# A change to a kernel

A Trainium2 kernel in raw Bass for eight cores. Each change is traced through the code before it is run; then its result is given, and at the end why.

## The inputs

From the reference program:

~~~python
kernel_name = 'mk_seq_postln_d1_jaxref_2048_6a10a5'
~~~

The reference program's inputs, by name, type and shape, before any split over the cores:

~~~text
L0_attn_x: float32 [8, 2048, 2048]
L0_attn_nu_log: float32 [256]
L0_attn_theta_log: float32 [256]
L0_attn_B_re: float32 [256, 2048]
L0_attn_B_im: float32 [256, 2048]
L0_attn_C_re: float32 [2048, 256]
L0_attn_C_im: float32 [2048, 256]
L0_attn_D: float32 [2048]
L0_ffn_norm_w: float32 [2048]
L0_ffn_w_gv: float32 [16384, 2048]
L0_ffn_w_out: float32 [2048, 8192]
~~~

## The kernel

This version passes the check below. Parts that the changes do not touch are left out, as marked.

~~~python
import numpy as np
import ml_dtypes
import concourse.bass as bass
import concourse.mybir as mybir
from concourse.bass_utils import run_bass_kernel_spmd
F32 = mybir.dt.float32
BF16 = mybir.dt.bfloat16
F16 = mybir.dt.float16
F8 = mybir.dt.float8e4
I32 = mybir.dt.int32
AF = mybir.ActivationFunctionType
OP = mybir.AluOpType
AX = mybir.AxisListType
D = 2048
T = 2048
NS = 256
OH = 8192
UN = OH // 128
# ... lines 19 to 21 left out
TWO_PI = 6.283185307179586
RND = 1536.0
# ... lines 24 to 31 stand in the diff
        self.known, self.at, self.n, self.sem = known, {}, {}, {}
    def did(self, sem, *event):
        self.n[sem] = self.n.get(sem, 0) + 1
        if event:
            self.at[event] = (sem, self.n[sem])
        return self.sem[sem], 1
    def landed(self, sem, *event):
        self.n[sem] = self.n.get(sem, 0) + 16
        if event:
            self.at[event] = (sem, self.n[sem])
        return self.sem[sem], 16
    def when(self, *event):
        sem, value = ("vec", 1) if self.known is None else self.known[event]
        return self.sem[sem], value
    def own(self, sem):
        return self.sem[sem], self.n[sem]
def build_program(known=None):
    nc = bass.Bass("TRN2", target_bir_lowering=False)
    C = Count(known)
    did, landed, when, own = C.did, C.landed, C.when, C.own
    x_h = nc.dram_tensor("x", [T, D], F32, kind="ExternalInput").ap()
    B_h = nc.dram_tensor("B", [128, 16, 512], F32, kind="ExternalInput").ap()
    C_h = nc.dram_tensor("C", [128, 4, D], F32, kind="ExternalInput").ap()
    nul_h = nc.dram_tensor("nul", [128, 2], F32, kind="ExternalInput").ap()
# ... lines 56 to 63 stand in the diff
    ones_h = nc.inline_tensor(np.ones((128, 128), np.float32), "ones").ap()
# ... lines 65 to 71 stand in the diff
    arena = nc.alloc_sbuf_tensor("arena", [128, WORDS], F32)
    ps = nc.alloc_psum_tensor("ps", [128, 4096], F32)
    def f32(at, n):
        return arena[:, at:at + n]
    def f16(at, n):
        return arena[:, at:at + n // 2].bitcast(F16)
    def b16(at, n):
        return arena[:, at:at + n // 2].bitcast(BF16)
    def f8(at, n):
        return arena[:, at:at + n // 4].bitcast(F8)
    def bank(k):
# ... lines 83 to 93 stand in the diff
    wtot = col(82)
    stat = [col(108 + 24 * k, 24) for k in range(2)]
# ... lines 96 to 110 left out
    XR = [f32(at, 2048) for at in (24576, 26624, 28672, 30720)]
    cosT = [f32(32768 + nh * 1024, 512) for nh in range(2)]
    sinT = [f32(32768 + nh * 1024 + 512, 512) for nh in range(2)]
    H = b16(34816, 2048).rearrange("p (s t) -> p s t", s=4)
    t1, t2, t3, t4 = (f32(35840 + 512 * k, 512) for k in range(4))
# ... lines 116 to 122 stand in the diff
        return f16(op_at(o, u), 4096)
    BB = [b16(op_at(3, 1), 4096).rearrange("p (a n) -> p a n", a=8),
          b16(op_at(2, 1), 4096).rearrange("p (a n) -> p a n", a=8)]
    QUAD = {(0, 0): 0, (0, 1): 3, (1, 0): 1, (1, 1): 2}
    SX11, SX12, SX21, SS1, SS2 = (f16(28672 + 512 * k, 1024) for k in range(5))
    SX22 = [f16(28672 + 512 * (5 + k), 1024) for k in range(2)]
    SS4 = [f16(28672 + 512 * (7 + k), 1024) for k in range(2)]
    RAW = [f32(33280 + 1024 * k, 1024) for k in range(3)]
    SGN = [f16(36352 + 512 * k, 1024) for k in range(2)]
    dqrep = f32(37376, 2048)
    MX, MN = b16(39424, 2048), b16(40448, 2048)
# ... lines 134 to 144 stand in the diff
    Z = [f32(36864 + 2048 * k, 2048) for k in range(4)]
    TF = [f32(45056, 2048), f32(43008, 2048)]
    HR = [arena[:, 47616 + 1024 * k:47616 + 1024 * (k + 1)] for k in range(3)]
# ... lines 148 to 166 stand in the diff
        s.dma_start(out=c_id, in_=id_h[:]).then_inc(*landed("d_const"))
        s.dma_start(out=c_idh, in_=idh_h[:]).then_inc(*landed("d_const"))
        s.dma_start(out=c_idb, in_=idb_h[:]).then_inc(*landed("d_const"))
        s.dma_start(out=c_ones, in_=ones_h[:]).then_inc(*landed("d_const", "const"))
        s.dma_start(out=iota, in_=iota_h[:]).then_inc(*landed("d_iota", "iota"))
        for i in range(4):
            s.dma_start(out=XR[i], in_=x_h[i * 128:(i + 1) * 128, :]).then_inc(*landed(f"d_xa{i}", "x", 0, i))
# ... lines 174 to 230 stand in the diff
        for i in range(3, 7):
            s.wait_ge(*when("q2", i - 3))
            hrload(i)
        s.wait_ge(*when("am2t", 1))
        for i in range(4):
            s.dma_start(out=Z[i], in_=x1sp[i]).then_inc(*landed(f"d_z{i}", "z1", 0, i))
        for n in range(32):
            c, kq, du = n // 8, n % 8 // 2, n % 2
            if n % 8 == 4 and c:
                for i in range(4):
                    s.wait_ge(*when("out", c - 1, i))
                    s.dma_start(out=Z[i], in_=x1sp[c * 4 + i]).then_inc(*landed(f"d_z{i}", "z1", c, i))
# ... lines 243 to 248 stand in the diff
                    hrload(i)
        for i in range(4):
            for half in range(2):
                s.wait_ge(*when("fin" if half == 0 else "finb", 3, i))
                s.dma_start(out=out_h[(12 + i) * 128:(13 + i) * 128, half * 1024:(half + 1) * 1024],
                            in_=Z[i][:, half * 1024:(half + 1) * 1024]).then_inc(*landed("d_oh", "oh"))
# ... lines 255 to 257 left out
    def pool_program(g):
        for k in range(2):
            g.dma_start(out=BB[k], in_=B_h[:, 8 * k:8 * k + 8, :]).then_inc(*landed(f"d_b{k}", "b", k))
        g.dma_start(out=CB, in_=C_h[:]).then_inc(*landed("d_c", "c"))
        g.wait_ge(*when("rep"))
        g.tensor_scalar(DR, DR, 1.0, None, OP.add).then_inc(*did("pool", "dr"))
        for c in range(NC):
# ... lines 265 to 268 left out
            for i in range(4):
                k = c * 4 + i
                g.wait_ge(*when("x1", c, i))
                g.dma_start(out=x1sp[k], in_=XR[i]).then_inc(*landed(f"d_st{i}", "x1st", c, i))
# ... lines 273 to 277 left out
                if c + 1 < NC and i:
# ... lines 279 to 281 left out
                    g.dma_start(out=XR[i - 1], in_=x_h[r0:r0 + 128, :]).then_inc(
                        *landed(f"d_xb{i - 1}", "x", c + 1, i - 1))
            if c + 1 < NC:
                g.wait_ge(*when("x1st", c, 3))
                g.wait_ge(*own("pool"))
# ... lines 287 to 324 stand in the diff
                k = c * 4 + i
                g.dma_start(out=out_h[k * 128:(k + 1) * 128, :], in_=Z[i]).then_inc(
                    *landed(f"d_out{i}", "out", c, i))
    def act_program(a):
        abs_at = [0]
# ... lines 330 to 336 stand in the diff
            a.wait_ge(*when("xt", c, i, g))
            if c and i == 0 and g == 0:
# ... lines 339 to 342 left out
        def q_evict(c, i, kh):
# ... lines 344 to 347 left out
            a.activation(operand(QUAD[kh, h], u).rearrange("p (a t) -> p a t", a=8)[:, :, i * 128:(i + 1) * 128],
                         bank(6 + kh).bitcast(F16).rearrange("p (a t) -> p a t", a=8), AF.Copy,
                         bias=-RND).then_inc(*did("act", "qe", c, i, kh))
# ... lines 351 to 355 left out
        a.activation(pA, nul, AF.Abs).then_inc(*did("act"))
# ... lines 357 to 372 left out
            a.activation(cosT[nh] if which == 0 else sinT[nh], t3, AF.Sin, scale=-TWO_PI).then_inc(
                *did("act", "trig", k))
# ... lines 375 to 403 stand in the diff
        for c in range(NC):
            a.wait_ge(*when("rep_mm", c))
# ... lines 406 to 411 left out
        abs_sum(NABS)
        def sign(j, qd):
            if j >= UN:
                return
            n = 4 * j + qd
            dst = (SX11, SX12, SX21, SX22[j % 2])[qd]
            a.wait_ge(*when("w", n))
            if n == 0:
                a.wait_ge(*when("th"))
                a.wait_ge(*when("hn", 3, 3))
            if qd == 0 and j:
                a.wait_ge(*when("mm", j - 1, 1))
                a.wait_ge(*when("S3", j - 1))
            elif qd == 1 and j:
                a.wait_ge(*when("mm", j - 1, 2))
                a.wait_ge(*when("S4", j - 1))
            elif qd == 2 and j:
                a.wait_ge(*when("mm", j - 1, 7))
            elif qd == 3 and j >= 2:
                a.wait_ge(*when("mm", j - 2, 4))
            a.activation(dst, RAW[n % 3], AF.Sign, bias=nth).then_inc(*did("act"))
# ... lines 433 to 460 stand in the diff
            if j < UN:
                a.wait_ge(*when("mm", j, 1))
                if j >= 2:
                    a.wait_ge(*when("h2", j - 2, 0))
# ... lines 465 to 498 stand in the diff
            a.activation(HR[i % 3].bitcast(F16), TF[i % 2 if i < 4 else 0], AF.Copy, bias=RND).then_inc(*did("act", "rd", i))
        def root2(c, i):
            a.wait_ge(*when("var2", c, i))
            a.activation(sq2[i], sq2[i], AF.Sqrt).then_inc(*did("act", "root2", c, i))
        def final(c, i):
            a.wait_ge(*when("nm", c, i))
            z_ = Z[i] if c < 3 else Z[i][:, 0:1024]
            a.activation(z_, z_, AF.Identity, bias=nm2[i], scale=rc2[i]).then_inc(*did("act", "fin", c, i))
# ... lines 507 to 530 left out
    def pe_program(t):
        def x_transpose(c, i):
            t.wait_ge(*when("x", c, i))
            for g in range(4):
# ... lines 535 to 537 left out
                for k in range(4):
                    at = (4 * g + k) * 128
                    r = t.transpose(bank(4 + g % 2)[:, k * 128:(k + 1) * 128], XR[i][:, at:at + 128], c_id)
                r.then_inc(*did("pe", "xt", c, i, g))
        def q_transpose(c, i):
            t.wait_ge(*when("q", c, i))
            k0 = c * 4 + i
            for kh in range(2):
                if k0:
                    t.wait_ge(*when("qe", (k0 - 1) // 4, (k0 - 1) % 4, kh))
                for k in range(8):
                    at = (8 * kh + k) * 128
# ... lines 550 to 600 left out
        def gv(j, p):
            dst = pair({1: j % 2, 3: j % 2, 5: j % 2, 6: j % 2, 2: 2, 4: 3, 7: 3}[p])
# ... lines 603 to 607 left out
            r.then_inc(*did("pe", "mm", j, p))
# ... lines 609 to 611 left out
        for j in range(UN + 1):
# ... lines 613 to 637 left out
            if j == 22:
                t.wait_ge(*when("osum"))
                t.matmul(pair(3)[:, 0:1], c_ones, wtot, start=True, stop=True).then_inc(*did("pe", "otot"))
                t.wait_ge(*when("thw"))
# ... lines 642 to 646 left out
        t.wait_ge(*when("c11", UN - 1))
# ... lines 648 to 650 left out
        def s2mm(c):
            t.wait_ge(*when("diag2", c))
            if c == 0:
                t.wait_ge(*when("g12", UN - 2))
            t.matmul(bank(0) if c == 0 else bank(4), c_ones, DG, start=True, stop=True).then_inc(
                *did("pe", "s2mm", c))
        def om(n, p):
# ... lines 658 to 666 stand in the diff
        t.wait_ge(*when("c21", UN - 1))
        for k in range(12):
            r = t.transpose(bank(6 + k // 8).bitcast(BF16)[:, k % 8 * 128:(k % 8 + 1) * 128],
                            MX[:, 512 + k * 128:512 + (k + 1) * 128], c_idb)
        r.then_inc(*did("pe", "mxt", 1))
# ... lines 672 to 678 stand in the diff
                    t.wait_ge(*when("g12", UN - 1))
                if n >= 2:
                    t.wait_ge(*when("a12", n - 2))
                om(n, 1)
            if n:
                t.wait_ge(*when("a22a", n - 1))
                om(n - 1, 3)
                t.wait_ge(*when("a22c", n - 1))
                om(n - 1, 4)
            if n == 32:
                break
            if n == 0:
                t.wait_ge(*when("q2", 3))
                om(n, 2)
            t.wait_ge(*when("C2", m, 2))
            t.wait_ge(*when("a11a", n))
            om(n, 6)
            if n:
# ... lines 697 to 700 left out
                om(n, 2)
            t.wait_ge(*when("C2", m, 4))
            if n:
# ... lines 704 to 709 stand in the diff
    def vec_program(v):
        def after():
            v.wait_ge(*own("vec"))
        v.wait_ge(*when("p2"))
        v.tensor_scalar(pB, pB, 1.0, None, OP.add).then_inc(*did("vec", "v1"))
        v.wait_ge(*when("p3"))
        v.tensor_scalar(pA, nul, 0.0, None, OP.max).then_inc(*did("vec"))
        after()
        v.tensor_tensor(pA, pA, pB, OP.add).then_inc(*did("vec", "v3"))
        v.wait_ge(*when("p7"))
        v.tensor_scalar(gam, gam, -1.0, 1.0, OP.mult, OP.add).then_inc(*did("vec"))
        after()
        v.tensor_scalar(gam, gam, 0.0, None, OP.max).then_inc(*did("vec", "v5"))
        v.wait_ge(*when("theta"))
        v.wait_ge(*when("iota"))
        v.tensor_scalar(thl, thl, 1.0 / TWO_PI, None, OP.mult).then_inc(*did("vec"))
        after()
        for k in range(4):
            nh, which = k // 2, k % 2
            after()
            v.tensor_scalar(t1, iota, thl[:, nh:nh + 1], 0.25 if which == 0 else 0.0, OP.mult, OP.add).then_inc(
                *did("vec"))
            after()
            v.tensor_copy(t2.bitcast(I32), t1).then_inc(*did("vec"))
# ... lines 734 to 736 left out
            v.tensor_copy(t3, t2.bitcast(I32)).then_inc(*did("vec"))
            after()
            v.tensor_tensor(t1, t1, t3, OP.subtract).then_inc(*did("vec"))
            after()
            v.scalar_tensor_tensor(t3, t1, 0.5, t1, OP.is_gt, OP.subtract).then_inc(*did("vec", "frac", k))
        def rotate(c, nh):
# ... lines 743 to 751 left out
            v.scalar_tensor_tensor(t1, br, g, co, OP.mult, OP.mult).then_inc(*did("vec"))
            v.wait_ge(*when("bu", c, 2 + nh))
            v.scalar_tensor_tensor(t2, bi, g, si, OP.mult, OP.mult).then_inc(*did("vec"))
            v.scalar_tensor_tensor(t3, br, g, si, OP.mult, OP.mult).then_inc(*did("vec"))
            v.scalar_tensor_tensor(t4, bi, g, co, OP.mult, OP.mult).then_inc(*did("vec"))
            after()
            v.tensor_tensor(t1, t1, t2, OP.add).then_inc(*did("vec"))
            v.tensor_tensor(t3, t3, t4, OP.subtract).then_inc(*did("vec"))
            after()
            v.tensor_tensor_scan(t2, a_col, t1, 0.0 if c == 0 else car(nh, 0), OP.mult, OP.add).then_inc(*did("vec"))
            v.tensor_tensor_scan(t4, a_col, t3, 0.0 if c == 0 else car(nh, 1), OP.mult, OP.add).then_inc(*did("vec"))
            after()
            v.tensor_tensor(t1, t2, co, OP.mult).then_inc(*did("vec"))
            v.tensor_tensor(t3, t4, si, OP.mult).then_inc(*did("vec"))
# ... lines 766 to 768 left out
            v.tensor_tensor(H[:, nh, :], t1, t3, OP.add).then_inc(*did("vec"))
            v.tensor_tensor(car(nh, 0), t1[:, 511:512], t3[:, 511:512], OP.add).then_inc(*did("vec"))
            after()
            v.tensor_tensor(t1, t4, co, OP.mult).then_inc(*did("vec"))
            v.tensor_tensor(t3, t2, si, OP.mult).then_inc(*did("vec"))
            after()
            v.tensor_tensor(H[:, 2 + nh, :], t1, t3, OP.subtract).then_inc(*did("vec"))
            v.tensor_tensor(car(nh, 1), t1[:, 511:512], t3[:, 511:512], OP.subtract).then_inc(*did("vec", "H", c, nh))
        def norm_stats(c, i):
# ... lines 778 to 780 left out
            v.tensor_tensor(XR[i], XR[i], ps[:, 0:2048], OP.add).then_inc(*did("vec", "z", c, i))
# ... lines 782 to 787 left out
            v.tensor_scalar(sq[k][:, 0:1], mv[k][:, 1:2], EPS, None, OP.add).then_inc(*did("vec"))
            after()
            v.scalar_tensor_tensor(sq[k][:, 1:2], sq[k][:, 0:1], EPS, mv[k][:, 1:2], OP.mult, OP.add).then_inc(
                *did("vec", "var", c, i))
        def norm_apply(c, i):
# ... lines 793 to 796 left out
            v.tensor_tensor(rr[k], sq[k][:, 0:1], rc[k][:, 1:2], OP.mult).then_inc(*did("vec"))
            v.tensor_scalar(XR[i], XR[i], mv[k][:, 0:1], rc[k][:, 0:1], OP.subtract, OP.mult).then_inc(
                *did("vec", "x1", c, i))
        def quantise(c, i):
# ... lines 801 to 804 left out
            v.tensor_reduce(mabs[k], HN, AX.X, OP.max, apply_absolute_value=True).then_inc(*did("vec"))
            after()
            v.tensor_scalar(a_i, mabs[k], rr[k], 1e-5, OP.mult, OP.max).then_inc(*did("vec"))
# ... lines 808 to 810 left out
            v.tensor_scalar(sc[k], tmpc[k], rr[k], QB, OP.mult, OP.mult).then_inc(*did("vec"))
# ... lines 812 to 814 left out
            v.tensor_scalar(Q16, HN, sc[k], RND, OP.mult, OP.add).then_inc(*did("vec", "q", c, i))
# ... lines 816 to 839 left out
        for u in range(2):
            Y11, Y21, Y22, Y12 = (operand(o, u) for o in range(4))
            T1, T2, T4 = (operand(o, u) for o in range(4, 7))
            v.tensor_tensor(T1, Y12, Y11, OP.subtract).then_inc(*did("vec"))
            after()
            v.tensor_tensor(T2, Y22, T1, OP.subtract).then_inc(*did("vec"))
            v.tensor_tensor(Y12, Y22, Y12, OP.subtract).then_inc(*did("vec"))
            after()
            v.tensor_tensor(T4, Y21, T2, OP.subtract).then_inc(*did("vec", "T4"))
        v.wait_ge(*when("abs", NABS - 1))
        v.reduce_sum(wtot, slots, axis=AX.X).then_inc(*did("vec", "wsum"))
        v.wait_ge(*when("wtot"))
        v.tensor_scalar(th, bank(7)[:, 0:1], 1.0 / (D * 2.0 * OH), 1e-5, OP.mult, OP.max).then_inc(*did("vec"))
        after()
        v.tensor_scalar(nth, th, -0.5, None, OP.mult).then_inc(*did("vec"))
        after()
        v.tensor_scalar(th, th, 0.5, None, OP.mult).then_inc(*did("vec", "th"))
        after()
        def qadd(j, qd):
# ... lines 859 to 861 left out
            dst = (SX11, SX12, SX21, SX22[j % 2])[qd]
            v.wait_ge(*when("sg", n))
            v.tensor_tensor(dst, dst, SGN[n % 2], OP.add).then_inc(*did("vec", "qa", n))
        def combos(j):
            after()
            if j:
                v.wait_ge(*when("mm", j - 1, 5))
            v.tensor_tensor(SS1, SX21, SX22[j % 2], OP.add).then_inc(*did("vec", "S1", j))
            after()
            if j:
                v.wait_ge(*when("mm", j - 1, 6))
            v.tensor_tensor(SS2, SS1, SX11, OP.subtract).then_inc(*did("vec", "S2", j))
            v.tensor_tensor(SX21, SX11, SX21, OP.subtract).then_inc(*did("vec", "S3", j))
            after()
# ... lines 876 to 889 stand in the diff
            v.tensor_tensor(MN[:, lo:hi], MN[:, lo:hi], H2[:, lo:hi], OP.min).then_inc(*did("vec"))
            after()
            v.tensor_scalar(MN[:, lo:hi], MN[:, lo:hi], -1.0, None, OP.mult).then_inc(*did("vec"))
            after()
            v.tensor_tensor(MX[:, lo:hi], MX[:, lo:hi], MN[:, lo:hi], OP.max).then_inc(*did("vec", "mx2", part))
        qadd(0, 0)
        v.wait_ge(*when("dqr", 3))
        v.tensor_scalar(dqrep, dqrep, th, 1.0 / QB, OP.mult, OP.mult).then_inc(*did("vec"))
        v.tensor_scalar(dqv, am, th, 1.0 / QB, OP.mult, OP.mult).then_inc(*did("vec", "dqv"))
        qadd(0, 1)
        qadd(0, 2)
        for j in range(UN + 1):
            if j:
                v.wait_ge(*when("mm", j - 1, 7))
                v.wait_ge(*when("u", j - 1))
                v.tensor_tensor(BU, BU, pair(3), OP.add).then_inc(*did("vec", "c22", j - 1))
            if j < UN:
# ... lines 907 to 912 stand in the diff
                v.wait_ge(*when("mm", j - 1, 4))
                v.wait_ge(*when("y", j - 1))
                v.tensor_tensor(BY, BY, pair(3), OP.add).then_inc(*did("vec", "c21", j - 1))
# ... lines 916 to 919 left out
                v.tensor_tensor(H2[:, 0:1024], BY, BS1[(j - 1) % 2], OP.mult).then_inc(*did("vec", "h2", j - 1, 0))
            if j == UN:
# ... lines 922 to 927 stand in the diff
                    v.wait_ge(*when("h2st", j - 2, 1))
                v.tensor_tensor(H2[:, 1024:2048], BU, BG, OP.mult).then_inc(*did("vec", "h2", j - 1, 1))
            if j == UN:
# ... lines 931 to 935 left out
                    v.tensor_copy(MX, H2).then_inc(*did("vec"))
                    v.tensor_copy(MN, H2).then_inc(*did("vec", "mxn", j - 1))
                else:
                    v.tensor_tensor(MX, MX, H2, OP.max).then_inc(*did("vec"))
                    v.tensor_tensor(MN, MN, H2, OP.min).then_inc(*did("vec", "mxn", j - 1))
            v.wait_ge(*when("mm", j, 2))
            v.wait_ge(*when("s1", j))
            v.tensor_tensor(BS1[j % 2], BS1[j % 2], pair(2), OP.add).then_inc(*did("vec", "c11", j))
            after()
# ... lines 945 to 950 stand in the diff
                    *did("vec"))
                after()
# ... lines 953 to 960 stand in the diff
            v.wait_ge(*when("mxt", part))
            for where, k, c in tiles:
                v.tensor_reduce(s2c[:, c * 4:c * 4 + 4],
                                bank(where).bitcast(BF16).rearrange("p (k t) -> p k t", k=8)[:, k:k + 4, :],
                                AX.X, OP.max).then_inc(*did("vec", "am2t", part))
            lo, hi = (0, 4) if part == 0 else (4, 16)
            s_, d_, q_ = s2c[:, lo:hi], dq2[:, lo:hi], dqv[:, lo:hi]
            after()
            v.tensor_tensor(d_, s_, q_, OP.mult).then_inc(*did("vec"))
            after()
            v.tensor_scalar(d_, d_, 1e-5, None, OP.max).then_inc(*did("vec"))
# ... lines 972 to 974 left out
            v.tensor_tensor(s_, s_, q_, OP.mult).then_inc(*did("vec"))
            after()
            v.tensor_scalar(s_, s_, QB, None, OP.mult).then_inc(*did("vec"))
            v.tensor_scalar(d_, d_, thw, 0.5 / QB, OP.mult, OP.mult).then_inc(*did("vec"))
# ... lines 979 to 986 left out
        def scale2(i):
            m = i // 4
            v.wait_ge(*when("hr", i))
            if i == 0:
                v.wait_ge(*when("h2st", UN - 1, 0))
                v.wait_ge(*when("h2st", UN - 1, 1))
# ... lines 993 to 1004 left out
        def whole2(i):
            m, g = i // 4, i % 4
            kh, mm = g // 2, (g % 2) * 4
            v.wait_ge(*when("rd", i))
            if m >= 2:
                v.wait_ge(*when("om", 2 * (m - 2) + 1, 4))
            elif m == 0 and g == 0:
                v.wait_ge(*when("mm", UN - 1, 4))
            for h in range(2):
                src = HR[i % 3].bitcast(F16).rearrange("p (j u h t) -> p j u h t", j=4, u=2, h=2)[:, :, :, h, :]
                dst = xs(m % 2, 2 * h + kh).rearrange("p (j u t) -> p j u t", j=8, u=2)[:, mm:mm + 4, :, :]
                v.tensor_scalar(dst, src, -RND, None, OP.add).then_inc(*did("vec", "q2", i))
        def combos2(m, first):
            X11, X12, X21, X22, S1, S2, S4 = (xs(m % 2, o) for o in range(7))
            after()
            if first:
                v.tensor_tensor(S1, X21, X22, OP.add).then_inc(*did("vec", "C2", m, 1))
                after()
                v.tensor_tensor(S2, S1, X11, OP.subtract).then_inc(*did("vec", "C2", m, 2))
            else:
                v.tensor_tensor(S4, X12, S2, OP.subtract).then_inc(*did("vec", "C2", m, 3))
                v.tensor_tensor(X21, X11, X21, OP.subtract).then_inc(*did("vec", "C2", m, 4))
        def acc(n, h, dh):
            at = (n % 2) * 1024 + dh * 512
            return ACC[:, :, h, at:at + 512]
        def take(n, p, bankpair, h, dh, name, first):
            src = pair(bankpair).rearrange("p (u d) -> p u d", u=2)
            v.wait_ge(*when("om", n, p))
            after()
            if first:
                v.tensor_copy(acc(n, h, dh), src).then_inc(*did("vec", name, n))
            else:
                v.tensor_tensor(acc(n, h, dh), acc(n, h, dh), src, OP.add).then_inc(*did("vec", name, n))
        stat2 = [slots[:, 24 * i:24 * i + 24] for i in range(4)]
        def residual(c, du, i):
# ... lines 1040 to 1042 left out
            v.scalar_tensor_tensor(z_, ACC[:, i // 2, i % 2, du * 1024:(du + 1) * 1024], dq2[:, n:n + 1], z_,
                                   OP.mult, OP.add).then_inc(*did("vec", "res", c, du))
# ... lines 1045 to 1051 left out
            v.tensor_scalar(sq2[i], mv2[i][:, 1:2], EPS / 4, None, OP.add).then_inc(*did("vec", "var2", c, i))
# ... lines 1053 to 1144 left out
        def last_apply(i):
            z_ = Z[i][:, 1024:2048]
            after()
            v.tensor_scalar(z_, z_, rc2[i], nm2[i], OP.mult, OP.add).then_inc(*did("vec", "finb", 3, i))
# ... lines 1149 to 1160 left out
    for name, one in zip(SEMS, held):
        C.sem[name] = one.__enter__()
# ... lines 1163 to 1168 left out
    for one in reversed(held):
        one.__exit__(None, None, None)
    return nc, C.at
_CACHE = {}
def kernel(L0_attn_x, L0_attn_nu_log, L0_attn_theta_log, L0_attn_B_re,
           L0_attn_B_im, L0_attn_C_re, L0_attn_C_im, L0_attn_D,
           L0_ffn_norm_w, L0_ffn_w_gv, L0_ffn_w_out):
    x = np.asarray(L0_attn_x)
    BATCH = x.shape[0]
    if "nc" not in _CACHE:
# ... lines 1179 to 1187 stand in the diff
    c = np.ascontiguousarray(c.T.reshape(4, 128, D).transpose(1, 0, 2))
    nul = np.ascontiguousarray(np.asarray(L0_attn_nu_log).reshape(2, 128).T)
    thl = np.ascontiguousarray(np.asarray(L0_attn_theta_log).reshape(2, 128).T)
    Dv = np.ascontiguousarray(np.broadcast_to(np.asarray(L0_attn_D).reshape(1, D), (128, D)))
    nw = np.ascontiguousarray(np.broadcast_to(np.asarray(L0_ffn_norm_w).reshape(1, D), (128, D)))
    in_maps = []
    for bb in range(BATCH):
        in_maps.append({"x": np.ascontiguousarray(x[bb]), "B": b, "C": c, "nul": nul, "thl": thl,
                        "Dv": Dv, "nw": nw, "wg": wg, "wo": wo})
    res = run_bass_kernel_spmd(nc, in_maps, core_ids=list(range(BATCH)))
    out = np.empty((BATCH, T, D), dtype=np.float32)
# ... lines 1199 to 1201 left out
~~~

## The check

Each version is built for the chip and then run in the instruction-level simulator with its race detector on. The run must end, and the outputs must be finite and agree with the reference within bounds. A version can fail by a data race, a semaphore race, a deadlock, NaN or inf, wrong values, a read of memory that it has not written, or a refusal by the build. The simulator fills memory that was never written with NaN and refuses most reads of bytes that still belong to an earlier tile.

## Change 1, to the kernel above

~~~diff
--- before.py
+++ after.py
@@ -24,8 +24,8 @@
 OPS = {1: 0, 2: 1, 3: 2, 7: 3, 5: 4, 6: 5, 4: 6}
 SEMS = ("vec", "act", "pe", "pool", "d_const", "d_rep", "d_iota", "d_b0", "d_b1", "d_c",
         "d_xa0", "d_xa1", "d_xa2", "d_xa3", "d_xb0", "d_xb1", "d_xb2", "d_xb3",
-        "d_st0", "d_st1", "d_st2", "d_st3", "d_abs0", "d_abs1", "d_abs2", "d_w0", "d_w1", "d_w2", "d_wo",
-        "d_h20", "d_h21", "d_wc", "d_wb0", "d_wb1", "d_hr0", "d_hr1", "d_hr2", "d_z0", "d_z1", "d_z2", "d_z3",
+        "d_st0", "d_st1", "d_st2", "d_st3", "d_abs0", "d_abs1", "d_abs2", "d_abs3", "d_abs4", "d_abs5", "d_abs6", "d_w0", "d_w1", "d_w2", "d_wo0", "d_wo1",
+        "d_h20", "d_h21", "d_wc0", "d_wc1", "d_wa0", "d_wa1", "d_wb0", "d_wb1", "d_hr0", "d_hr1", "d_hr2", "d_z0", "d_z1", "d_z2", "d_z3",
         "d_oh", "d_out0", "d_out1", "d_out2", "d_out3")
 class Count:
     def __init__(self, known):
@@ -56,8 +56,8 @@
     thl_h = nc.dram_tensor("thl", [128, 2], F32, kind="ExternalInput").ap()
     Dv_h = nc.dram_tensor("Dv", [128, D], F32, kind="ExternalInput").ap()
     nw_h = nc.dram_tensor("nw", [128, D], F32, kind="ExternalInput").ap()
-    wg_h = nc.dram_tensor("wg", [UN, 128, 4096], F32, kind="ExternalInput").ap()
-    wo_h = nc.dram_tensor("wo", [32, 128, 4096], F32, kind="ExternalInput").ap()
+    wg_h = nc.dram_tensor("wg", [4 * UN, 128, 1024], F32, kind="ExternalInput").ap()
+    wo_h = nc.dram_tensor("wo", [128, 128, 1024], F32, kind="ExternalInput").ap()
     id_h = nc.inline_tensor(np.eye(128, dtype=np.float32), "ident").ap()
     idh_h = nc.inline_tensor(np.eye(128, dtype=np.float16), "identh").ap()
     idb_h = nc.inline_tensor(np.eye(128, dtype=ml_dtypes.bfloat16), "identb").ap()
@@ -65,7 +65,8 @@
     iota_h = nc.inline_tensor(np.tile(np.arange(1, 513, dtype=np.float32), (128, 1)), "iota").ap()
     x1sp = nc.dram_tensor("x1sp", [16, 128, D], F32, kind="Internal").ap()
     h2sp = nc.dram_tensor("h2sp", [NC, 128, UN, 512], BF16, kind="Internal").ap()
-    wcs = nc.dram_tensor("wcs", [4, 2, 128, 8, 3584], F8, kind="Internal").ap()
+    wca = nc.dram_tensor("wca", [4, 2, 128, 8, 2, 768], F8, kind="Internal").ap()
+    wcb = nc.dram_tensor("wcb", [4, 2, 128, 8, 2, 1024], F8, kind="Internal").ap()
     out_h = nc.dram_tensor("out", [T, D], F32, kind="ExternalOutput").ap()
     h2st = h2sp.rearrange("(u h) p j t -> h p u j t", h=2)
     WORDS = 53184
@@ -83,11 +84,11 @@
         return ps[:, k * 512:(k + 1) * 512]
     def pair(k):
         return ps[:, k * 1024:(k + 1) * 1024]
-    KB = 52480
+    KB = 52352
     c_id, c_ones, c_idh, c_idb = f32(KB, 128), f32(KB + 128, 128), f16(KB + 256, 128), b16(KB + 320, 128)
-    slots = f32(KB + 384, 128)
+    slots = f32(KB + 384, 256)
     def col(k, n=1):
-        return arena[:, KB + 512 + k:KB + 512 + k + n]
+        return arena[:, KB + 640 + k:KB + 640 + k + n]
     nul, thl, pA, pB, mag, gam = col(0, 2), col(2, 2), col(4, 2), col(6, 2), col(8, 2), col(10, 2)
     th, nth, thw, nthw = col(14), col(15), col(16), col(17)
     am, dqv, s2c, dq2 = col(18, 16), col(34, 16), col(50, 16), col(66, 16)
@@ -116,7 +117,7 @@
     DR, NW, HN = f32(37888, 2048), f32(39936, 2048), f32(41984, 2048)
     iota = HN[:, 0:512]
     Q16 = f16(44032, 2048)
-    AB = [f32(45056 + 2048 * k, 2048) for k in range(3)]
+    AB = [f32(45056 + 1024 * k, 1024) for k in range(7)]
     def op_at(o, u):
         return o * 4096 + u * 2048
     def operand(o, u):
@@ -134,11 +135,13 @@
     BS1 = [f32(41472 + 1024 * k, 1024) for k in range(2)]
     BY, BU, BG = (f32(43520 + 1024 * k, 1024) for k in range(3))
     H2 = b16(46592, 2048)
-    WRAW = f32(47616, 2048)
-    QW = f16(49664, 2048)
+    WRAW = [f32(47616 + 1024 * k, 1024) for k in range(2)]
+    QW = [f16(49664 + 512 * k, 1024) for k in range(2)]
     SGW = f16(50688, 1024)
-    CMB = f8(51200, 3584)
-    WB = [f8(7168 * k, 28672).rearrange("p (m o n) -> p m o n", m=8, o=7) for k in range(2)]
+    CMB = [f8(51200 + 448 * k, 1792) for k in range(2)]
+    WA = [f8(7168 * k, 12288).rearrange("p (m c o n) -> p m c o n", m=8, c=2, o=3) for k in range(2)]
+    WBB = [f8(7168 * k + 3072, 16384).rearrange("p (m c o n) -> p m c o n", m=8, c=2, o=4) for k in range(2)]
+    MOVA, MOVB = {1: 0, 2: 1, 6: 2}, {3: 0, 7: 1, 5: 2, 4: 3}
     def xs(b, o):
         return f16(14336 + 7168 * b + 1024 * o, 2048)
     ACC = f32(28672, 8192).rearrange("p (u h d) -> p u h d", u=2, h=2)
@@ -148,19 +151,18 @@
     S2R = [f32(50688 + 512 * k, 512) for k in range(2)]
     DG = f32(51712, 512)
     XO = {1: 0, 2: 1, 7: 2, 4: 3, 5: 4, 6: 5, 3: 6}
-    NABS = 128
-    NWA = 64
-    ITEMS = 64
-    def wpos(j, pos):
+    NABS = 4 * UN
+    NWA = 128
+    def wpos(j, place):
         if j < 22:
-            k = j * 3 + pos
-            return ("sum", k) if k < NWA else None
-        if j >= 23 and pos != 1:
-            first = [k for k in range(ITEMS) if 23 + k * 40 // ITEMS == j]
-            n = 0 if pos == 0 else 1
-            return ("item", first[n]) if n < len(first) else None
-        return None
-    WPLACES = [(j, p) for j in range(UN) for p in range(3) if wpos(j, p)]
+            k = j * 6 + place
+            return [("sum", k)] if k < NWA else []
+        if 23 <= j < 63:
+            lo, hi = (j - 23) * NWA // 40, (j - 22) * NWA // 40
+            places = (0, 2, 3, 5) if hi - lo == 4 else (0, 2, 5)
+            return [("item", lo + places.index(place))] if place in places else []
+        return []
+    WORDER = [one for j in range(UN) for place in range(6) for one in wpos(j, place)]
     def sync_program(s):
         s.dma_start(out=nul, in_=nul_h[:]).then_inc(*landed("d_const"))
         s.dma_start(out=thl, in_=thl_h[:]).then_inc(*landed("d_const"))
@@ -174,57 +176,67 @@
         s.dma_start(out=DR, in_=Dv_h[:]).then_inc(*landed("d_rep"))
         s.dma_start(out=NW, in_=nw_h[:]).then_inc(*landed("d_rep", "rep"))
         for n in range(NABS):
-            if n >= 3:
-                s.wait_ge(*when("abs", n - 3))
-            s.dma_start(out=AB[n % 3], in_=wg_h[n // 2][:, (n % 2) * 2048:(n % 2 + 1) * 2048]).then_inc(
-                *landed(f"d_abs{n % 3}", "ld", n))
+            if n >= 7:
+                s.wait_ge(*when("abs", n - 7))
+            s.dma_start(out=AB[n % 7], in_=wg_h[n]).then_inc(*landed(f"d_abs{n % 7}", "ld", n))
         def wgload(n):
             if n < 4 * UN:
-                s.dma_start(out=RAW[n % 3], in_=wg_h[n // 4][:, (n % 4) * 1024:(n % 4 + 1) * 1024]).then_inc(
+                s.dma_start(out=RAW[n % 3], in_=wg_h[n]).then_inc(
                     *landed(f"d_w{n % 3}", "w", n))
         def woload(i):
-            kind, k = wpos(*WPLACES[i])
-            s.dma_start(out=WRAW, in_=wo_h[k // 2][:, (k % 2) * 2048:(k % 2 + 1) * 2048]).then_inc(
-                *landed("d_wo", "wo", kind, k))
+            if i < len(WORDER):
+                kind, k = WORDER[i]
+                if i >= 2:
+                    s.wait_ge(*when("wused", *WORDER[i - 2]))
+                s.dma_start(out=WRAW[i % 2], in_=wo_h[k]).then_inc(
+                    *landed(f"d_wo{i % 2}", "wo", kind, k))
         s.wait_ge(*when("H", 3, 1))
         s.wait_ge(*when("mix", 3, 3))
         for n in range(3):
             wgload(n)
         s.wait_ge(*when("abs", NABS - 1))
-        s.wait_ge(*when("abs", NABS - 2))
+        for n in range(2, 8):
+            s.wait_ge(*when("abs", NABS - n))
         woload(0)
-        i = 1
+        woload(1)
+        i = 2
         for j in range(-1, UN - 1):
             for qd in range(4):
-                if j >= 0 and qd < 3 and wpos(j, qd):
-                    kind, k = wpos(j, qd)
-                    if i < len(WPLACES):
-                        s.wait_ge(*when("wused", kind, k))
+                for place in ((), (0, 1, 2), (3,), (4,))[qd]:
+                    if j >= 0 and wpos(j, place):
                         woload(i)
-                    i += 1
+                        i += 1
                 s.wait_ge(*when("sg", 4 * (j + 1) + qd))
                 wgload(4 * (j + 1) + qd + 3)
+            if j >= 0 and wpos(j, 5):
+                woload(i)
+                i += 1
+        def waload(n):
+            s.dma_start(out=WA[n % 2].rearrange("p m c o n -> p m (c o n)"),
+                        in_=wca[n % 8 // 2, n % 2].rearrange("p m c n -> p m (c n)")).then_inc(
+                *landed(f"d_wa{n % 2}", "wa", n))
         def wbload(n):
-            kq, du = n % 8 // 2, n % 2
-            for g in range(2):
-                s.dma_start(out=WB[n % 2][:, 4 * g:4 * g + 4].rearrange("p m o n -> p m (o n)"),
-                            in_=wcs[kq, du][:, 4 * g:4 * g + 4, :]).then_inc(
-                    *landed(f"d_wb{n % 2}", "wb", n))
+            s.dma_start(out=WBB[n % 2].rearrange("p m c o n -> p m (c o n)"),
+                        in_=wcb[n % 8 // 2, n % 2].rearrange("p m c n -> p m (c n)")).then_inc(
+                *landed(f"d_wb{n % 2}", "wb", n))
         def hrload(i):
             m, g = i // 4, i % 4
             c, kq = m // 4, m % 4
             j0 = (32 if g >= 2 else 0) + kq * 8 + (g % 2) * 4
             s.dma_start(out=HR[i % 3].bitcast(BF16), in_=h2sp[c][:, j0:j0 + 4, :].rearrange("p j t -> p (j t)")
                         ).then_inc(*landed(f"d_hr{i % 3}", "hr", i))
-        s.wait_ge(*when("wc", ITEMS - 1))
-        s.wait_ge(*when("cmb", ITEMS - 1))
+        s.wait_ge(*when("wc", NWA - 1))
+        s.wait_ge(*when("wc", NWA - 2))
+        s.wait_ge(*when("cmb", NWA - 1))
         s.wait_ge(*when("h2st", UN - 2, 0))
         s.wait_ge(*when("h2st", UN - 2, 1))
         for i in range(3):
             hrload(i)
         s.wait_ge(*when("mm", UN - 1, 2))
+        waload(0)
         wbload(0)
-        s.wait_ge(*when("mm", UN - 1, 4))
+        s.wait_ge(*when("mm", UN - 1, 3))
+        waload(1)
         wbload(1)
         s.wait_ge(*when("h2st", UN - 1, 0))
         s.wait_ge(*when("h2st", UN - 1, 1))
@@ -243,6 +255,10 @@
             if n >= 1 and n + 1 < 32:
                 s.wait_ge(*when("om", n - 1, 4))
                 wbload(n + 1)
+            if n + 2 < 32:
+                s.wait_ge(*when("om", n, 2))
+                s.wait_ge(*when("om", n, 6))
+                waload(n + 2)
             for i in range(7 + n * 2, 9 + n * 2):
                 if i < 64:
                     s.wait_ge(*when("q2", i - 3))
@@ -287,38 +303,45 @@
                 r0 = (c + 1) * 512 + 3 * 128
                 g.dma_start(out=XR[3], in_=x_h[r0:r0 + 128, :]).then_inc(*landed("d_xb3", "x", c + 1, 3))
         def combine(k):
-            q11, q12, q21, q22 = (QW[:, 512 * i:512 * (i + 1)] for i in range(4))
-            cm = [CMB[:, 512 * i:512 * (i + 1)] for i in range(7)]
-            g.wait_ge(*when("wadd", k, 1))
-            if k:
-                g.wait_ge(*when("wc", k - 1))
-            g.tensor_copy(cm[0], q11, saturate=False).then_inc(*did("pool"))
-            g.tensor_copy(cm[1], q21, saturate=False).then_inc(*did("pool"))
-            g.tensor_copy(cm[2], q22, saturate=False).then_inc(*did("pool"))
-            g.tensor_tensor(cm[3], q22, q12, OP.subtract, saturate=False).then_inc(*did("pool"))
-            g.tensor_tensor(cm[4], q12, q11, OP.subtract, saturate=False).then_inc(*did("pool"))
+            q11, q12, q21, q22 = (QW[k % 2][:, 256 * i:256 * (i + 1)] for i in range(4))
+            y11, y21, t2_, y22, t3_, t1_, t4_ = (CMB[k % 2][:, 256 * i:256 * (i + 1)] for i in range(7))
+            g.wait_ge(*when("wadd", k))
+            if k >= 2:
+                g.wait_ge(*when("wc", k - 2))
+            g.tensor_tensor(t1_, q12, q11, OP.subtract, saturate=False).then_inc(*did("pool"))
+            g.tensor_copy(y11, q11, saturate=False).then_inc(*did("pool"))
+            g.tensor_tensor(t3_, q22, q12, OP.subtract, saturate=False).then_inc(*did("pool"))
             g.wait_ge(*own("pool"))
-            g.tensor_tensor(cm[5], q22, cm[4], OP.subtract, saturate=False).then_inc(*did("pool"))
+            g.tensor_tensor(t2_, q22, t1_, OP.subtract, saturate=False).then_inc(*did("pool"))
+            g.tensor_copy(y21, q21, saturate=False).then_inc(*did("pool"))
+            g.tensor_copy(y22, q22, saturate=False).then_inc(*did("pool"))
             g.wait_ge(*own("pool"))
-            g.tensor_tensor(cm[6], q21, cm[5], OP.subtract, saturate=False).then_inc(*did("pool", "cmb", k))
+            g.tensor_tensor(t4_, q21, t2_, OP.subtract, saturate=False).then_inc(*did("pool", "cmb", k))
             g.wait_ge(*own("pool"))
-            mm, du = k // 2, k % 2
-            g.dma_start(out=wcs[mm // 8, du][:, mm % 8, :], in_=CMB).then_inc(*landed("d_wc", "wc", k))
+            mm, du, ch = k // 4, k // 2 % 2, k % 2
+            g.dma_start(out=wca[mm // 8, du][:, mm % 8, ch, :], in_=CMB[k % 2][:, 0:768]).then_inc(
+                *landed(f"d_wc{k % 2}"))
+            g.dma_start(out=wcb[mm // 8, du][:, mm % 8, ch, :], in_=CMB[k % 2][:, 768:1792]).then_inc(
+                *landed(f"d_wc{k % 2}", "wc", k))
         def h2store(j, h):
             g.wait_ge(*when("h2", j, h))
             g.dma_start(out=h2st[h][:, :, j, :], in_=H2[:, h * 1024:(h + 1) * 1024].rearrange(
                 "p (u t) -> p u t", u=2)).then_inc(*landed(f"d_h2{h}", "h2st", j, h))
+        def combine_at(j, place):
+            for kind, k in wpos(j, place):
+                if kind == "item":
+                    combine(k)
         for j in range(UN + 1):
-            if j < UN and wpos(j, 0) and wpos(j, 0)[0] == "item" and j == 23:
-                pass
-            if j:
+            if j:
+                combine_at(j - 1, 5)
                 h2store(j - 1, 0)
-            if j < UN and wpos(j, 0) and wpos(j, 0)[0] == "item":
-                combine(wpos(j, 0)[1])
+            if j < UN:
+                combine_at(j, 0)
             if j:
                 h2store(j - 1, 1)
-            if j < UN and wpos(j, 2) and wpos(j, 2)[0] == "item":
-                combine(wpos(j, 2)[1])
+            if j < UN:
+                combine_at(j, 2)
+                combine_at(j, 3)
         for c in range(NC - 1):
             for i in range(4):
                 g.wait_ge(*when("fin", c, i))
@@ -330,7 +353,7 @@
         def abs_sum(count):
             for n in range(abs_at[0], min(abs_at[0] + count, NABS)):
                 a.wait_ge(*when("ld", n))
-                a.activation(AB[n % 3], AB[n % 3], AF.Abs, accum_out=slots[:, n:n + 1]).then_inc(
+                a.activation(AB[n % 7], AB[n % 7], AF.Abs, accum_out=slots[:, n:n + 1]).then_inc(
                     *did("act", "abs", n))
             abs_at[0] = min(abs_at[0] + count, NABS)
         def x_evict(c, i, g):
@@ -375,29 +398,28 @@
         for i in range(4):
             for g in range(4):
                 x_evict(0, i, g)
-                if g % 2:
-                    abs_sum(1)
+                abs_sum(1)
         for c in range(NC):
-            abs_sum(9)
+            abs_sum(18)
             root(c, 0)
-            abs_sum(2)
+            abs_sum(4)
             root(c, 1)
-            abs_sum(2)
+            abs_sum(4)
             root(c, 2)
             q_evict(c, 0, 0)
             q_evict(c, 0, 1)
-            abs_sum(2)
+            abs_sum(4)
             root(c, 3)
             q_evict(c, 1, 0)
             q_evict(c, 1, 1)
-            abs_sum(2)
+            abs_sum(4)
             q_evict(c, 2, 0)
             q_evict(c, 2, 1)
             for i in range(4):
                 if c + 1 < NC:
                     for g in range(4):
                         x_evict(c + 1, i, g)
-                    abs_sum(2)
+                    abs_sum(4)
                 if i == 0:
                     q_evict(c, 3, 0)
                     q_evict(c, 3, 1)
@@ -433,28 +455,22 @@
             if n >= 2:
                 a.wait_ge(*when("qa", n - 2))
             a.activation(SGN[n % 2], RAW[n % 3], AF.Sign, bias=th).then_inc(*did("act", "sg", n))
-        def wplace(j, pos):
-            if not wpos(j, pos):
-                return
-            kind, k = wpos(j, pos)
-            a.wait_ge(*when("wo", kind, k))
-            if kind == "sum":
-                a.activation(WRAW, WRAW, AF.Abs, accum_out=slots[:, k:k + 1]).then_inc(
-                    *did("act", "wused", kind, k))
-                return
-            if k == 0:
-                a.wait_ge(*when("thw"))
-            else:
-                a.wait_ge(*when("cmb", k - 1))
-            for half in range(2):
-                part = WRAW[:, half * 1024:(half + 1) * 1024]
-                a.activation(QW[:, half * 1024:(half + 1) * 1024], part, AF.Sign, bias=nthw).then_inc(*did("act"))
-                if half:
-                    a.wait_ge(*when("wadd", k, 0))
-                elif k:
-                    a.wait_ge(*when("wadd", k - 1, 1))
-                a.activation(SGW, part, AF.Sign, bias=thw).then_inc(*did("act", "wsg", k, half))
-            C.at["wused", kind, k] = C.at["wsg", k, 1]
+        def wplace(j, place):
+            for kind, k in wpos(j, place):
+                raw = WRAW[WORDER.index((kind, k)) % 2]
+                a.wait_ge(*when("wo", kind, k))
+                if kind == "sum":
+                    a.activation(raw, raw, AF.Abs, accum_out=slots[:, k:k + 1]).then_inc(
+                        *did("act", "wused", kind, k))
+                    continue
+                if k == 0:
+                    a.wait_ge(*when("thw"))
+                if k >= 2:
+                    a.wait_ge(*when("cmb", k - 2))
+                a.activation(QW[k % 2], raw, AF.Sign, bias=nthw).then_inc(*did("act"))
+                if k:
+                    a.wait_ge(*when("wadd", k - 1))
+                a.activation(SGW, raw, AF.Sign, bias=thw).then_inc(*did("act", "wused", kind, k))
         for qd in range(4):
             sign(0, qd)
         for j in range(UN + 1):
@@ -465,34 +481,36 @@
                 if j == 0:
                     a.wait_ge(*when("wsum"))
                 a.activation(BS1[j % 2], pair(j % 2), AF.Copy).then_inc(*did("act", "s1", j))
+            sign(j + 1, 0)
             if j:
                 a.wait_ge(*when("g12", j - 1))
                 a.activation(BG, BG, AF.Silu).then_inc(*did("act", "silu12", j - 1))
             if j == UN:
                 break
             wplace(j, 0)
-            sign(j + 1, 0)
             a.wait_ge(*when("mm", j, 6))
             if j:
                 a.wait_ge(*when("h2", j - 1, 0))
             a.activation(BY, pair(j % 2), AF.Copy).then_inc(*did("act", "y", j))
-            wplace(j, 1)
+            wplace(j, 2)
             sign(j + 1, 1)
             a.wait_ge(*when("g11", j))
             a.activation(BS1[j % 2], BS1[j % 2], AF.Silu).then_inc(*did("act", "silu11", j))
-            wplace(j, 2)
+            wplace(j, 3)
             sign(j + 1, 2)
             a.wait_ge(*when("mm", j, 5))
             if j:
                 a.wait_ge(*when("h2", j - 1, 1))
             a.activation(BU, pair(j % 2), AF.Copy).then_inc(*did("act", "u", j))
             sign(j + 1, 3)
+            wplace(j, 5)
         def s2rep(c):
             a.wait_ge(*when("s2mm", c))
             if c >= 2:
                 a.wait_ge(*when("hs", (c - 1) * 16 - 1))
             else:
-                a.wait_ge(*when("wc", ITEMS - 1))
+                a.wait_ge(*when("wc", NWA - 1))
+                a.wait_ge(*when("wc", NWA - 2))
             a.activation(S2R[c % 2], bank(0) if c == 0 else bank(4), AF.Copy).then_inc(*did("act", "s2r", c))
         def round2(i):
             a.wait_ge(*when("hs", i))
@@ -658,9 +676,12 @@
             dst = pair({1: n % 2, 3: n % 2, 5: n % 2, 6: n % 2, 2: 2, 4: 3, 7: 3}[p])
             x_ = xs(n // 2 % 2, XO[p])
             for mm in range(8):
+                w_ = WA[n % 2][:, mm, :, MOVA[p], :] if p in MOVA else WBB[n % 2][:, mm, :, MOVB[p], :]
                 for u in range(2):
-                    r = t.matmul(dst[:, u * 512:(u + 1) * 512], x_[:, (mm * 2 + u) * 128:(mm * 2 + u + 1) * 128],
-                                 WB[n % 2][:, mm, OPS[p], :], start=(mm == 0 and p in (1, 2, 7)), stop=(mm == 7), skip_group_check=p in (3, 4, 5, 6))
+                    r = t.matmul(dst[:, u * 512:(u + 1) * 512].rearrange("p (c n) -> p c n", c=2),
+                                 x_[:, (mm * 2 + u) * 128:(mm * 2 + u + 1) * 128], w_,
+                                 start=(mm == 0 and p in (1, 2, 7)), stop=(mm == 7),
+                                 skip_group_check=p in (3, 4, 5, 6))
             r.then_inc(*did("pe", "om", n, p))
         s2mm(0)
         t.wait_ge(*when("mx2", 1))
@@ -672,7 +693,7 @@
         for n in range(33):
             m = n // 2
             if n < 32:
-                t.wait_ge(*when("wb", n))
+                t.wait_ge(*when("wa", n))
                 t.wait_ge(*when("q2", 4 * m + 1))
                 if n == 0:
                     t.wait_ge(*when("s2r", 0))
@@ -704,6 +725,7 @@
                 t.wait_ge(*when("a21c", n - 1))
             else:
                 t.wait_ge(*when("am2t", 1))
+            t.wait_ge(*when("wb", n))
             om(n, 7)
             t.wait_ge(*when("a21a", n))
             om(n, 5)
@@ -876,14 +898,17 @@
             if j >= 2:
                 v.wait_ge(*when("mm", j - 2, 3))
             v.tensor_tensor(SS4[j % 2], SX12, SS2, OP.subtract).then_inc(*did("vec", "S4", j))
-        def wadd(j, pos):
-            if not wpos(j, pos) or wpos(j, pos)[0] != "item":
-                return
-            k = wpos(j, pos)[1]
-            for half in range(2):
-                v.wait_ge(*when("wsg", k, half))
-                q_ = QW[:, half * 1024:(half + 1) * 1024]
-                v.tensor_tensor(q_, q_, SGW, OP.add).then_inc(*did("vec", "wadd", k, half))
+        def wadd(j, place):
+            for kind, k in wpos(j, place):
+                if kind == "item":
+                    v.wait_ge(*when("wused", kind, k))
+                    v.tensor_tensor(QW[k % 2], QW[k % 2], SGW, OP.add).then_inc(*did("vec", "wadd", k))
+        def wabs(j, place):
+            for kind, k in wpos(j, place):
+                if kind == "sum":
+                    v.wait_ge(*when("wo", kind, k))
+                    v.tensor_reduce(slots[:, k:k + 1], WRAW[WORDER.index((kind, k)) % 2], AX.X, OP.add,
+                                    apply_absolute_value=True).then_inc(*did("vec", "wused", kind, k))
         def largest(lo, hi, part):
             after()
             v.tensor_tensor(MX[:, lo:hi], MX[:, lo:hi], H2[:, lo:hi], OP.max).then_inc(*did("vec"))
@@ -907,6 +932,7 @@
                 qadd(j, 3)
                 combos(j)
             if j:
+                wadd(j - 1, 5)
                 v.wait_ge(*when("mm", j - 1, 3))
                 after()
                 v.tensor_tensor(BG, pair((j - 1) % 2), dqrep[:, 1024:2048], OP.mult).then_inc(*did("vec", "g12", j - 1))
@@ -922,6 +948,7 @@
                 largest(0, 512, 0)
             if j < UN:
                 wadd(j, 0)
+                wabs(j, 1)
             if j:
                 v.wait_ge(*when("silu12", j - 1))
                 if j >= 2:
@@ -945,6 +972,7 @@
             v.tensor_tensor(BS1[j % 2], BS1[j % 2], dqrep[:, 0:1024], OP.mult).then_inc(*did("vec", "g11", j))
             if j == 22:
                 v.wait_ge(*when("wused", "sum", NWA - 1))
+                v.wait_ge(*when("wused", "sum", NWA - 2))
                 v.reduce_sum(wtot, slots[:, 0:NWA], axis=AX.X).then_inc(*did("vec", "osum"))
                 v.wait_ge(*when("otot"))
                 v.tensor_scalar(thw, pair(3)[:, 0:1], 1.0 / (D * float(OH)), 1e-5, OP.mult, OP.max).then_inc(
@@ -953,8 +981,10 @@
                 v.tensor_scalar(nthw, thw, -0.5, None, OP.mult).then_inc(*did("vec"))
                 after()
                 v.tensor_scalar(thw, thw, 0.5, None, OP.mult).then_inc(*did("vec", "thw"))
+            wadd(j, 2)
             qadd(j + 1, 1)
-            wadd(j, 2)
+            wadd(j, 3)
+            wabs(j, 4)
             qadd(j + 1, 2)
         def scales2(part):
             tiles = [(4, 0, 0)] if part == 0 else [(6, 0, 2), (6, 4, 1), (7, 0, 3)]
@@ -1179,9 +1209,9 @@
         _CACHE["nc"], _CACHE["at"] = build_program(build_program()[1])
     nc = _CACHE["nc"]
     w = np.asarray(L0_ffn_w_gv).reshape(2, UN, 128, 2, 8, 128)[::-1]
-    wg = np.ascontiguousarray(w.transpose(1, 5, 0, 3, 4, 2)).reshape(UN, 128, 4096)
-    w = np.asarray(L0_ffn_w_out).T.reshape(2, 32, 128, 2, 2, 512)
-    wo = np.ascontiguousarray(w.transpose(1, 2, 3, 0, 4, 5)).reshape(32, 128, 4096)
+    wg = np.ascontiguousarray(w.transpose(1, 0, 3, 5, 4, 2)).reshape(4 * UN, 128, 1024)
+    w = np.asarray(L0_ffn_w_out).T.reshape(2, 32, 128, 2, 2, 2, 256)
+    wo = np.ascontiguousarray(w.transpose(1, 3, 5, 2, 0, 4, 6)).reshape(128, 128, 1024)
     b = np.concatenate([np.asarray(L0_attn_B_re), np.asarray(L0_attn_B_im)], 0)
     b = np.ascontiguousarray(b.T.reshape(16, 128, 512).transpose(1, 0, 2))
     c = np.concatenate([np.asarray(L0_attn_C_re), np.asarray(L0_attn_C_im)], 1)
~~~

### Trace

1. Hunks in diff order.
   - SEMS: seven `d_abs`, two each of `d_wo`, `d_wc` and `d_wa`.
   - `wg`, `wo`: contiguous 1024-column pieces. `wcs` is split into `wca` and `wcb`.
   - `KB` 52480→52352, `slots` 128→256. `AB` becomes seven 1024-word buffers.
   - `WRAW`, `QW`, `CMB` are doubled at half size. `WB` is split into `WA` and `WBB`.
   - `wpos`: six places, 128 pieces, order `WORDER`.
   - Sync: `woload` waits inside; `waload`/`wbload` replace `wbload`.
   - Pool: `combine` on 256-column quarters, two DMAs.
   - Act: abs counts doubled, `wplace` changed, `sign(j + 1, 0)` moved before Silu.
   - PE: strided `w_`, separate `wa` and `wb` waits.
   - Vector: `wadd`, new `wabs`, extra wait at j = 22. Host transposes.

2. Space, in words. `c_id` starts at 52352. `AB[6]` is 51200..52224, `CMB[1]` is 51648..52096 and `DG` ends at 52224, all below `KB`. `slots` is 52736..52992, and `col(0)` is KB+640 = 52992, the old 52480+512. `WA` takes 12288/4 = 3072 words and `WBB` 4096, together 7168 per slot; two slots end at 14336, where `xs` begins.

3. Host layouts. `wg` transposed (1,0,3,5,4,2) gives index 4u + 2a + b and row (4,2), the same quarter the old slice `(n % 4) * 1024` took. `wo` axes are (half, mm, p, du, dh, ch, n). Transposed (1,3,5,2,0,4,6) they give k = 4mm + 2du + ch, matching `k // 4, k // 2 % 2, k % 2`, and row (half, dh, n), matching `q11, q12, q21, q22`.

4. Operand map. Old `OPS` with `cm`: 1 q11, 2 q21, 3 q22, 7 q22-q12, 5 q12-q11, 6 T2, 4 T4. New `CMB` order is y11, y21, t2 | y22, t3, t1, t4. `MOVA` {1:0, 2:1, 6:2} and `MOVB` {3:0, 7:1, 5:2, 4:3} agree. The cut at 768 falls after three quarters. The matmul output is viewed as (c n) = 2×256 inside one 512-column bank, with rhs [128, 2, 256] strided along the free dimension, so the shapes agree and the output stays in one bank.

5. `wpos` by hand. Sums: j=0 gives 0..5, and j=21 gives 126 and 127 at places 0 and 1. Items: j=23 is 0..2 at places (0,2,5), j=27 is 12..15 at (0,2,3,5), and j=62 ends at 127. `places.index(place)` follows ascending order, so `WORDER` is numeric in each part. Sums at places 0, 2, 3, 5 are taken by `wplace`, and 1 and 4 by `wabs`; none is taken twice or missed.

6. Can `WRAW` be overwritten early? Load i waits `when("wused", *WORDER[i - 2])`, the last reader of the same slot. Items register `wused` on the second Sign. The two initial loads follow abs waits for the last seven pieces, which cover all seven `AB` buffers.

7. Could sync, act and vector lock over loads? A piece is loaded at the sync position of the piece two earlier. In trip j=5: sync passes sg(6,0), then needs pieces 30, 31, 32. Act does piece 30 after `silu12`, vector does 31 after `h2(4,0)`, act does 32 after `y`. Only then does sync need sg(6,1), which act emits next. Piece 33 follows `g11`, and 34 is on vector after `qadd(6,1)`, before sync needs sg(6,3). Piece 35 follows sign(6,3). No wait points backward. At j=21, pieces 126 and 127 release items 0 and 1.

8. Slots. Act's first sum lies behind `wsum`. Vector's first `wabs` lies behind `wtot`, which PE raises after reading the reduced sum, so the old contents have been read. At j=22 vector waits for both pieces 126 (act) and 127 (vector); earlier pieces on each engine have smaller counts, so 128 columns are complete.

9. Item chain. For k=13, act waits `cmb` 11 before writing `QW[1]`, then `wadd` 12 before replacing `SGW`. Vector adds after `wused`, and pool waits `wadd` 13. Vector order is `wadd(j,0)`, `wadd(j,2)`, `wadd(j,3)`, and `wadd(j,5)` in trip j+1, the same as act's. Pool's `combine_at` order matches with the h2 stores between. `wplace(j,2)` needs `cmb` of place 5 of j-1, which pool runs before `h2store(j - 1, 0)`; no cycle appears.

10. Does one semaphore carry two DMAs unsafely? Pool puts both stores of k on `d_wc{k%2}`, and `wc` is named only at the second, so waiters need the full +32. The Trainium skill's DMA page says only the full count means landed. The next pair on that semaphore starts after `when("wc", k - 2)`. Sync and `s2rep` wait for both 127 and 126, covering both parities.

11. `combine` itself: t2 reads t1 after `own("pool")`, and t4 reads y21's source and t2 after a second wait. Integers reach at most 8, exact in fp8e4.

12. Does the moved `sign(j + 1, 0)` lock? It needs `mm(j,1)`, already passed by `s1`, and `S3(j)`, which vector issues in `combos(j)` before `g12(j-1)`, the old preceding wait. So it requires nothing later than before.

13. Weight slots in phase two. `WA[n%2]` is read by passes 1, 2, 6, and `waload(n+2)` waits `om(n,2)` and `om(n,6)`, with pass 1 issued earlier on PE. The Trainium skill's PSUM page says MATMULs start and complete in program order. `WBB` is last read by pass 4, guarded by `om(n - 1, 4)`. PE waits `wb n` before pass 7, its first reader. For the first loads, slot 1 spans operands 1 to 3, last used by passes 2, 7 and 3; vector's waits place 7 before 3, consistent with `mm(UN - 1, 3)` being enough. The PE lines for this tail are left out.

14. Are hr loads now too late? They follow `om(n,6)`. Before trip n, hr up to 6+2n are issued. `om(n,*)` needs q2 only to 4(n//2)+3, at most 2n+3. A lock would need vector to run scale2(7+2n) before `a11a(n)`. That schedule is left out, so no failure is shown.

15. `DG` overlaps `CMB[1]`, as it overlapped the old `CMB`. The lines writing `DG` are left out. Any path through `hr` passes both `wc` waits, but that cannot be confirmed.

16. Weighing. No printed line yields a certain fault. The riskiest new access is `waload(n+2)` over `WA[n%2]`, closed by the two `om` waits; the cost of their position is the unprinted hr lookahead, a possible deadlock. A possible race at `DG` ranks below it. The forecast is a pass.

Verdict before the run: it passes the check (chance of passing: 80 in 100).

### Result

The version passed the check.

## Why change 1 passed

A near version failed with a data race:

~~~text
RaceCondition: Single-core race (core 0)
WRITE(arena) without proper synchronization with prior op READ(arena) which is PE instruction #8249, but this WRITE is only synchronized with PE instructions through #8247. The current op is SDMA packets on HWDGE queue of SP (qSPDynamicHW) engines 0,1,2,3,4,5,6,7,8,9,10,11,12,13,14,15 (#796 on engine 0).
Prior Instruction I-17414 :  PE Matmult out=[dt.float32@ps_set+512:[[4096, 128], [1, 512]]] in=[dt.float8e4@arena_set+512:[[212736, 128], [768, 2], [1, 256]], dt.float16@arena_set+39040:[[106368, 128], [1, 128]]] start_tensor_calc=False stop_tensor_calc=False tile_size=(128, 128) tile_position=(0, 0) 
[cut]
~~~

From that version to this one:

~~~diff
--- before.py
+++ after.py
@@ -258,4 +258,5 @@
             if n + 2 < 32:
                 s.wait_ge(*when("om", n, 2))
+                s.wait_ge(*when("om", n, 6))
                 waload(n + 2)
             for i in range(7 + n * 2, 9 + n * 2):
~~~

Most fragile was reloading `WA[n % 2]` while PE may still read it. `WA` holds operands 1, 2 and 6, so its last reader is whichever of `om(n, 2)` and `om(n, 6)` PE issues later. For n ≥ 1 the printed order is `om(n, 6)`, then `om(n, 2)`; at n = 0 it is `om(0, 2)`, then `om(0, 6)`.

The added `s.wait_ge(*when("om", n, 6))` therefore matters only at n = 0, before `waload(2)`. Both events count on `pe`, and the Trainium skill's TensorE page says matmuls end in program order, so the two waits cover every reader.

The near version's message fits. Its fp8 operand at +512, steps 768 and 1, is `MOVA[6]` = 2 times 256 in `WA[0]`. Its fp16 operand at 39040 is `xs(0, 5)` (28672 + 10240) plus 128: pass 6, mm 0, u 1. Output +512 is the second half of `pair(0)`. The overwriting DMA on SP was synchronized only through #8247, reader #8249. The message names no n; 0 follows from the code order.

The deciding rule, from code and message, is that a reload waits for the slot's last read. The simulator pass does not settle the chip.

The trace in hindsight. The forecast was right. Step 13 decided it: it names passes 1, 2 and 6 as the readers of `WA` and quotes both `om` waits, and step 16 calls that the riskiest access. It did not note that the issue order of passes 2 and 6 differs at n = 0, where the second wait is the one that counts. The result settles, for the simulator, the doubts of step 14 (hr loads placed after `om(n, 6)`) and step 15 (`DG` over `CMB[1]`). Steps 8 (who raises `wtot`), 13 (the tail of phase one), 14 (the lookahead schedule) and 15 rested on left-out lines.

To carry over. When a reload is guarded by waits on the passes that read its buffer, list those passes and check in the first trip as well as a middle one which is issued last; a wait that is redundant in later trips may be the only guard in the first.
